# A change to a kernel

A Trainium2 kernel in Tile for eight cores. Each change is traced through the code before it is run; then its result is given, and at the end why.

## The inputs

From the reference program:

~~~python
kernel_name = 'mk_macaron_d1_jaxref_r4_af1aa5'
~~~

The reference program's inputs, by name, type and shape, before any split over the cores:

~~~text
L0_attn_x: bfloat16 [16, 1024, 256]
L0_attn_norm_w: bfloat16 [256]
L0_attn_w_in: bfloat16 [256, 1024]
L0_attn_conv_w: bfloat16 [512, 1, 4]
L0_attn_conv_b: bfloat16 [512]
L0_attn_w_x: bfloat16 [512, 48]
L0_attn_w_dt: bfloat16 [16, 512]
L0_attn_b_dt: bfloat16 [512]
L0_attn_A_log: bfloat16 [512, 16]
L0_attn_D: bfloat16 [512]
L0_attn_w_out: bfloat16 [512, 256]
L0_ffn_w_gate: bfloat16 [704, 256]
L0_ffn_w_up: bfloat16 [704, 256]
L0_ffn_w_down: bfloat16 [256, 704]
~~~

## The kernel

This version passes the check below.

~~~python
from concourse import bass, mybir
F32 = mybir.dt.float32
BF = mybir.dt.bfloat16
U16 = mybir.dt.uint16
I16 = mybir.dt.int16
F16 = mybir.dt.float16
RND = 1.5 * 2.0**32
A = mybir.AluOpType
AF = mybir.ActivationFunctionType
X = mybir.AxisListType.X
G = 4
AHEAD = 1500
CM = (1, 1, 1, 0)
CHUNKS = ((0, 0, 512), (1, 0, 512), (0, 512, 512), (1, 512, 512))
DM = 256
DI = 512
NS = 16
FI = 704
RMS_EPS = 1.1920928955078125e-07
def input_shard_spec():
    return {"L0_attn_x": (("core_a", "core_b", "hbm"), None, None)}
def kernel(tc, ins, outs):
    nc = tc.nc
    v, g_, s, pe = nc.vector, nc.gpsimd, nc.scalar, nc.tensor
    x_in = ins["L0_attn_x"]
    out = outs[0]
    import contextlib
    with contextlib.ExitStack() as st:
        cp = st.enter_context(tc.tile_pool(name="const", bufs=1))
        wp = st.enter_context(tc.tile_pool(name="work", bufs=2))
        ps = st.enter_context(tc.psum_pool(name="ps", bufs=2))
        dr = st.enter_context(tc.tile_pool(name="dr", bufs=2, space=bass.MemoryType.DRAM))
        ident = cp.tile([128, 128], BF, name="ident")
        v.memset(ident[:], 1.0)
        g_.affine_select(out=ident[:], in_=ident[:], compare_op=A.is_equal, fill=0.0, base=0, pattern=[[-1, 128]], channel_multiplier=1)
        mhalf = cp.tile([128, 2, G], F32, name="mhalf")
        v.memset(mhalf[:], -0.5)
        def quant(src, shape3, tag, bufs, ttag=None, stag=None, floor=1e-12, scale_eng=None, norm_eng=None):
            gg, J, B = shape3
            xn = wp.tile([128, gg, J, B], BF, name="xn", tag=tag, bufs=bufs)
            v.tensor_scalar(xn[:].bitcast(U16), src.bitcast(U16), 0x7FFF, None, A.bitwise_and)
            m8 = wp.tile([128, gg, J // 2, B], BF, name="m8", tag=ttag or tag + "t", bufs=4 if ttag else 2)
            v.tensor_tensor(m8[:], xn[:, :, 0:8, :], xn[:, :, 8:16, :], A.max)
            v.tensor_tensor(m8[:, :, 0:4, :], m8[:, :, 0:4, :], m8[:, :, 4:8, :], A.max)
            v.tensor_tensor(m8[:, :, 0:2, :], m8[:, :, 0:2, :], m8[:, :, 2:4, :], A.max)
            sc = wp.tile([128, 3, gg, B], BF, name="sc", tag=stag or tag + "s", bufs=2)
            v.tensor_tensor(sc[:, 0], m8[:, :, 0, :], m8[:, :, 1, :], A.max)
            v.tensor_scalar(sc[:, 1], sc[:, 0], 2.0**14 / 6.0, floor * 2.0**14, A.mult, A.max)
            with nc.allow_low_precision(reason="bf16 scale"):
                v.reciprocal(sc[:, 2], sc[:, 1])
            def bc(t):
                return t.unsqueeze(2).broadcast_to([128, gg, J, B])
            (norm_eng or v).tensor_tensor(xn[:].bitcast(F16), src, bc(sc[:, 2]), A.mult)
            v.tensor_scalar(xn[:].bitcast(I16), xn[:].bitcast(I16), RND, -RND, A.add, A.add)
            (scale_eng or v).tensor_tensor(xn[:], xn[:].bitcast(F16), bc(sc[:, 1]), A.mult)
            return xn
        wgu = cp.tile([128, 2, 2, 16, 44], BF, name="wgu")
        wd = cp.tile([128, 6, 256], BF, name="wd")
        def to_jb(wj, wr, engs):
            for i, e in enumerate(engs):
                o, r_ = wj[:, i, :, :], wr[:, i, :].rearrange("p (b j) -> p j b", j=16)
                (s.copy if e is s else e.tensor_copy)(o, r_)
        raws = {}
        def ffn_load():
            for w, key in enumerate(("L0_ffn_w_gate", "L0_ffn_w_up")):
                wr = wp.tile([128, 6, 256], BF, name="wr", tag="g", bufs=2)
                nc.sync.dma_start(out=wr[:, 0:5, :], in_=ins[key][0:640, :].rearrange("(i p) k -> p i k", p=128))
                nc.sync.dma_start(out=wr[0:64, 5, :], in_=ins[key][640:704, :])
                v.memset(wr[64:128, 5, :], 0.0)
                raws[w] = wr
            wr = wp.tile([128, 2, FI], BF, name="wr2", tag="hb", bufs=2)
            nc.sync.dma_start(out=wr[:], in_=ins["L0_ffn_w_down"][:, :].rearrange("(i p) k -> p i k", p=128))
            raws[2] = wr
        def up_weights(w, engs):
            wj = wp.tile([128, 6, 16, 16], BF, name="wj", tag="ht", bufs=3)
            to_jb(wj, raws[w], engs)
            q = quant(wj[:], (6, 16, 16), "cr", 4, "dg", "qhs")
            qf = q[:].rearrange("p i j b -> p i (j b)")
            for kt in range(2):
                pt = ps.tile([128, 704], BF, name="pt", tag="mm", bufs=2)
                for i in range(6):
                    r = 128 if i < 5 else 64
                    pe.transpose(pt[:, i * 128:i * 128 + r], qf[0:r, i, kt * 128:(kt + 1) * 128], ident[0:r, 0:r])
                s.copy(wgu[:, kt, w].rearrange("k j b -> k b j"), pt[:].rearrange("k (b j) -> k b j", j=16))
        def down_weights():
            wj = wp.tile([128, 2, 16, 44], BF, name="wj2", tag="ht", bufs=3)
            to_jb(wj, raws[2], (s, g_))
            q = quant(wj[:], (2, 16, 44), "cr", 4, "dg", "qhs")
            qf = q[:].rearrange("p i j b -> p i (j b)")
            for i in range(2):
                pt = ps.tile([128, 6, 128], BF, name="pt", tag="bv", bufs=2)
                for f in range(6):
                    r = 128 if f < 5 else 64
                    pe.transpose(pt[0:r, f, :], qf[:, i, f * 128:f * 128 + r], ident[:])
                s.copy(wd[:, 0:5, i * 128:(i + 1) * 128], pt[:, 0:5, :])
                s.copy(wd[0:64, 5, i * 128:(i + 1) * 128], pt[0:64, 5, :])
        state = cp.tile([128, 2, 4, 16], F32, name="state")
        def stats(xt, G, rms=False):
            bs = wp.tile([128, 4, 6], F32, name="bs", tag="bs", bufs=2)
            mv = wp.tile([128, 4, 2], F32, name="mv", tag="mv", bufs=2)
            for g in range(G):
                v.bn_stats(bs[:, g, :], xt[:, g, :])
            for g in range(G):
                v.bn_aggr(mv[:, g, :], bs[:, g, :])
            R = 2 if rms else 1
            rs = wp.tile([128, 2, 4], F32, name="rs", tag="rs", bufs=2)
            nm = wp.tile([128, 2, 4], F32, name="nm", tag="nm", bufs=2)
            v.tensor_scalar(rs[:, 0, 0:G], mv[:, 0:G, 1], 1e-5, None, A.add)
            if rms:
                v.tensor_scalar(rs[:, 1, 0:G], mv[:, 0:G, 1], 1.0 + RMS_EPS, 1e-5 * RMS_EPS, A.mult, A.add)
            g_.tensor_tensor(rs[:, 0:R, 0:G], rs[:, 0:R, 0:G], mhalf[:, 0:R, 0:G], A.pow)
            for r in range(R):
                v.scalar_tensor_tensor(nm[:, r, 0:G], mv[:, 0:G, 0], -1.0, rs[:, r, 0:G], A.mult, A.mult)
            return rs, nm
        def ffn_in(xt, G):
            rs, nm = stats(xt, G)
            xl = wp.tile([128, G, 16, 16], BF, name="xl", tag="xl", bufs=2)
            for g in range(G):
                s.activation(xl[:, g].rearrange("p j b -> p b j"), xt[:, g, :].rearrange("p (b j) -> p b j", j=16), AF.Identity, bias=nm[:, 0, g:g + 1], scale=rs[:, 0, g:g + 1])
            xq = quant(xl[:], (G, 16, 16), "qx", 2)
            xqf = xq[:].rearrange("p g j b -> p g (j b)")
            pt = ps.tile([128, 2, G, 128], BF, name="ptx", tag="tr", bufs=1)
            for k in range(2):
                for g in range(G):
                    pe.transpose(pt[:, k, g, :], xqf[:, g, k * 128:(k + 1) * 128], ident[:])
            xqT = wp.tile([128, 2, G, 128], BF, name="xqT", tag="xqT", bufs=2)
            s.copy(xqT[:], pt[:])
            return xqT
        group_end = []
        def together(acts, first, last):
            if group_end:
                tc.add_manual_dep(first.ins, group_end[-1].ins.name, mybir.DependencyInfo(mybir.DependencyClass.NoSync, mybir.DependencyReason.DATA), reason="groups")
            group_end.append(last)
            for i in acts:
                tc.add_manual_dep(i.ins, last.ins.name, mybir.DependencyInfo(mybir.DependencyClass.Sync, mybir.DependencyReason.DATA), reason="together")
        def ffn_up(xqT, G, alone):
            gu = wp.tile([128, G, 2, 2, 352], BF, name="gu", tag="gu", bufs=1)
            hs = []
            for g in range(G):
                if g % 2 == 0:
                    h = wp.tile([128, 2, 16, 44], BF, name="h", tag="hb", bufs=2)
                    hs.append(h)
                for hh in range(2):
                    pp = ps.tile([128, 2, 512], F32, name="pgu", tag="mm", bufs=2)
                    for w in range(2):
                        for k in range(2):
                            pe.matmul(pp[:, w, 0:352], xqT[:, k, g, :], wgu[:, k, w, hh * 8:hh * 8 + 8, :], start=k == 0, stop=k == 1)
                    if alone:
                        s.activation(gu[:, g, 0, hh], pp[:, 0, 0:352], AF.Silu)
                        v.tensor_tensor(h[:, g % 2, hh * 8:hh * 8 + 8].rearrange("p j b -> p (j b)"), gu[:, g, 0, hh], pp[:, 1, 0:352], A.mult)
                    else:
                        s.copy(gu[:, g, :, hh], pp[:, :, 0:352])
            if not alone:
                gf = gu[:].rearrange("p g w hh c -> p g w (hh c)")
                with tc.high_priority(offset=3 * AHEAD):
                    s.activation(gf[:, :, 0], gf[:, :, 0], AF.Silu)
                for i, h in enumerate(hs):
                    v.tensor_tensor(h[:].rearrange("p g j b -> p g (j b)"), gf[:, 2 * i:2 * i + 2, 0], gf[:, 2 * i:2 * i + 2, 1], A.mult)
            return hs
        def ffn_down(hs, xt, xo, alone, done=None):
            for g2, h in zip(range(0, 2 * len(hs), 2), hs):
                hq = quant(h[:], (2, 16, 44), "qh", 3, scale_eng=v if alone else g_)
                hqf = hq[:].rearrange("p g j b -> p g (j b)")
                po = ps.tile([128, 2, 256], F32, name="po", tag="y" if alone else "mm", bufs=1 if alone else 2)
                for g in range(2):
                    pt = ps.tile([128, 6, 128], BF, name="pth", tag="bv" if alone else "tr", bufs=2 if alone else 1)
                    for f in range(6):
                        r = 128 if f < 5 else 64
                        pe.transpose(pt[0:r, f, :], hqf[:, g, f * 128:f * 128 + r], ident[:])
                    hT = wp.tile([128, 6, 128], BF, name="hT", tag="hT", bufs=2)
                    cpy = v.tensor_copy if alone and g else s.copy
                    cpy(hT[:, 0:5, :], pt[:, 0:5, :])
                    cpy(hT[0:64, 5, :], pt[0:64, 5, :])
                    for f in range(6):
                        r = 128 if f < 5 else 64
                        pe.matmul(po[:, g, :], hT[0:r, f, :], wd[0:r, f, :], start=f == 0, stop=f == 5)
                v.scalar_tensor_tensor(xo[:, g2:g2 + 2, :], po[:], 0.5, xt[:, g2:g2 + 2, :], A.mult, A.add)
                if done is not None:
                    done(g2)
                    done(g2 + 1)
        tails = [cp.tile([128, 2, 3], BF, name=f"tail{i}") for i in range(2)]
        def front(x1, sq, t0, T, first=False):
            G = T // 128
            rs, nm = stats(x1, G, rms=True)
            rs1 = wp.tile([128, 4], F32, name="rs1", tag="rs1", bufs=2)
            v.tensor_scalar(rs1[:, 0:G], rs[:, 0, 0:G], 1.0, None, A.add)
            xn = wp.tile([128, G, 256], BF, name="xnm", tag="xl", bufs=2)
            base = x1
            for g in range(G):
                s.activation(xn[:, g, :], x1[:, g, :], AF.Identity, bias=nm[:, 1, g:g + 1], scale=rs[:, 1, g:g + 1])
            for g in range(G):
                g_.tensor_scalar(base[:, g, :], x1[:, g, :], rs1[:, g:g + 1], nm[:, 0, g:g + 1], A.mult, A.add)
            pt = ps.tile([128, 2, G, 128], BF, name="ptn", tag="tr", bufs=1)
            for k in range(2):
                for g in range(G):
                    pe.transpose(pt[:, k, g, :], xn[:, g, k * 128:(k + 1) * 128], ident[:])
            xnT = wp.tile([128, 2, 3 + T], BF, name="xnT", tag="xnT", bufs=2)
            if t0 == 0:
                g_.memset(xnT[:, :, 0:3], 0.0)
            else:
                g_.tensor_copy(xnT[:, :, 0:3], tails[sq][:])
            s.copy(xnT[:, :, 3:3 + T], pt[:].rearrange("p k g t -> p k (g t)"))
            if t0 + T < 1024:
                g_.tensor_copy(tails[sq][:], xnT[:, :, T:T + 3])
            us, szs, acts, mms = [], [], [], []
            pus = []
            for d2 in range(0, 4, 2):
                pu = ps.tile([128, 2, T], F32, name="pcv", tag="mm", bufs=2)
                for dt in (d2, d2 + 1):
                    for k in range(2):
                        for tap in range(4):
                            mm = pe.matmul(pu[:, dt - d2], wcv[:, k, tap, dt * 128:(dt + 1) * 128], xnT[:, k, tap:tap + T], start=(k == 0 and tap == 0), stop=(k == 1 and tap == 3))
                            mms.append(mm)
                    pus.append(pu[:, dt - d2])
            for dt in range(4):
                u = wp.tile([128, T], BF, name="u", tag="u", bufs=8)
                with tc.high_priority(offset=3 * AHEAD):
                    acts.append(s.activation(u[:], pus[dt], AF.Silu, bias=cbf[:, dt:dt + 1]))
                us.append(u)
            if not first:
                together(acts, mms[0], mms[-1])
            px = ps.tile([48, T], F32, name="px", tag="mm", bufs=2)
            for dt in range(4):
                pe.matmul(px[:], wx[:, dt, :], us[dt][:], start=dt == 0, stop=dt == 3)
            xd = wp.tile([48, T], BF, name="xd", tag="xd", bufs=1)
            s.copy(xd[:], px[:])
            cd = dr.tile([16, T], BF, name="cd", tag="cd", bufs=2)
            nc.sync.dma_start(out=cd[:], in_=xd[32:48, :])
            Cr = []
            for q in range(4):
                cr = wp.tile([128, 4, T], BF, name="cr", tag="cr", bufs=4)
                nc.sync.dma_start(out=cr[:], in_=cd[q * 4:q * 4 + 4, :].unsqueeze(0).broadcast_to([128, 4, T]))
                Cr.append(cr)
            acts, mms = [], []
            pzs = []
            for d2 in range(0, 4, 2):
                pz = ps.tile([128, 2, T], F32, name="pz", tag="mm", bufs=2)
                for dt in (d2, d2 + 1):
                    for k in range(2):
                        mms.append(pe.matmul(pz[:, dt - d2], wz[:, k, dt * 128:(dt + 1) * 128], xnT[:, k, 3:3 + T], start=k == 0, stop=k == 1))
                pzs.append(pz)
            for pz in pzs:
                sz = wp.tile([128, 2, T], BF, name="sz", tag="sz", bufs=4)
                with tc.high_priority(offset=3 * AHEAD):
                    acts.append(s.activation(sz[:], pz[:], AF.Silu))
                szs += [sz[:, 0], sz[:, 1]]
            if not first:
                together(acts, mms[0], mms[-1])
            pb = ps.tile([128, G, 16], F32, name="pb", tag="mm", bufs=2)
            for tt in range(G):
                for dt in range(4):
                    pe.matmul(pb[:, tt, :], us[dt][:, tt * 128:(tt + 1) * 128], wx[:, dt, 16:32], start=dt == 0, stop=dt == 3)
            Bt = wp.tile([128, G, 16], BF, name="Bt", tag="Bt", bufs=2)
            s.copy(Bt[:], pb[:])
            dgs = []
            for q in range(4):
                dg = wp.tile([128, G, 4, 128], BF, name="dg", tag="dg", bufs=4)
                for h in range(0, G, 2):
                    (v if first and q < 2 else g_).tensor_tensor(
                        dg[:, h:h + 2], ident[:].unsqueeze(1).unsqueeze(1).broadcast_to([128, 2, 4, 128]),
                        Bt[:, h:h + 2, q * 4:q * 4 + 4].unsqueeze(3).broadcast_to([128, 2, 4, 128]), A.mult)
                dgs.append(dg)
            dls = []
            vT = wp.tile([128, G, DI], BF, name="vT", tag="vT", bufs=2)
            acts, mms = [], []
            pds = []
            for d2 in range(0, 4, 2):
                pd = ps.tile([128, 2, T], F32, name="pd", tag="mm", bufs=2)
                for dt in (d2, d2 + 1):
                    mms.append(pe.matmul(pd[:, dt - d2], wdt[:, dt * 128:(dt + 1) * 128], xd[0:16, :], start=True, stop=True))
                    pds.append(pd[:, dt - d2])
            for dt in range(4):
                dl = wp.tile([128, T], F32, name="dl", tag="dl", bufs=8)
                with tc.high_priority(offset=3 * AHEAD):
                    acts.append(s.activation(dl[:], pds[dt], AF.Softplus, bias=b2[:, dt:dt + 1]))
                dls.append(dl)
            if not first:
                together(acts, mms[0], mms[-1])
            for dt in range(4):
                vv = wp.tile([128, T], BF, name="vv", tag="vv", bufs=2)
                v.tensor_tensor(vv[:], dls[dt][:], us[dt][:], A.mult)
                pv = ps.tile([128, G, 128], BF, name="pv", tag="tr", bufs=1)
                for tt in range(G):
                    pe.transpose(pv[:, tt, :], vv[:, tt * 128:(tt + 1) * 128], ident[:])
                s.copy(vT[:, :, dt * 128:(dt + 1) * 128], pv[:])
            return dict(us=us, szs=szs, Cr=Cr, dgs=dgs, dls=dls, vT=vT, base=base)
        cm = [0]
        def scan(f, x2, sq, t0, T):
            G = T // 128
            us, szs, Cr, dgs, dls, vT, base = (f[k] for k in ("us", "szs", "Cr", "dgs", "dls", "vT", "base"))
            pend = []
            pys = {}
            def emit_y(after):
                dt, q, gt = pend.pop(0)
                with contextlib.ExitStack() as es:
                    if after is not None:
                        es.enter_context(tc.issue_after(after))
                    if q == 0:
                        pys[dt] = ps.tile([128, T], F32, name="py", tag="y", bufs=1)
                        pe.matmul(pys[dt][:], diagD[:, dt, :], us[dt][:], start=True, stop=False)
                    es.enter_context(tc.high_priority(offset=AHEAD))
                    for i in range(4):
                        pe.matmul(pys[dt][:], ident[:], gt[:, i, :], start=False, stop=(q == 3 and i == 3))
                if q == 3:
                    v.tensor_tensor(szs[dt], szs[dt], pys[dt][:], A.mult)
            for dt in range(4):
                for q in range(4):
                    ht = wp.tile([128, 4, T], BF, name="ht", tag="ht", bufs=3)
                    for i in range(4):
                        n = q * 4 + i
                        dA = wp.tile([128, T], F32, name="dA", tag="dA", bufs=4)
                        s.activation(dA[:], dls[dt][:], AF.Exp, scale=nA[:, dt, n:n + 1])
                        pbv = ps.tile([128, T], F32, name="pbv", tag="bv", bufs=2)
                        with tc.high_priority(offset=AHEAD):
                          for tt in range(G):
                            last = pe.matmul(pbv[:, tt * 128:(tt + 1) * 128], vT[:, tt, dt * 128:(dt + 1) * 128], dgs[q][:, tt, i, :], start=True, stop=True)
                        init = 0.0 if t0 == 0 else state[:, sq, dt, n:n + 1]
                        v.tensor_tensor_scan(ht[:, i, :], dA[:], pbv[:], init, A.mult, A.add)
                        if i == 1 and len(pend) == 2:
                            emit_y(last.ins)
                    if t0 + T < 1024:
                        g_.tensor_copy(state[:, sq, dt, q * 4:q * 4 + 4], ht[:, :, T - 1])
                    gt = wp.tile([128, 4, T], BF, name="gt", tag="g", bufs=2)
                    eng = CM[cm[0] % len(CM)] and g_ or v
                    cm[0] += 1
                    with tc.high_priority(offset=AHEAD if eng is g_ else 0):
                        eng.tensor_tensor(gt[:], ht[:], Cr[q][:], A.mult)
                    pend.append((dt, q, gt))
            while pend:
                emit_y(None)
            for h in range(G // 2):
                po = ps.tile([128, 2, 256], F32, name="pop", tag="mm", bufs=2)
                for i in range(2):
                    tt = h * 2 + i
                    for dt in range(4):
                        pe.matmul(po[:, i, :], szs[dt][:, tt * 128:(tt + 1) * 128], wout[:, dt, :], start=dt == 0, stop=dt == 3)
                v.tensor_tensor(x2[:, h * 2:h * 2 + 2, :], base[:, h * 2:h * 2 + 2, :], po[:], A.add)
        def pre(sq, t0, T, first=False):
            G = T // 128
            xt = wp.tile([128, G, 256], BF, name="xt", tag="xt", bufs=2)
            nc.sync.dma_start(out=xt[:], in_=x_in[sq, t0:t0 + T, :].rearrange("(g p) d -> p g d", p=128))
            x1 = wp.tile([128, G, 256], F32, name="x1", tag="x1", bufs=4)
            if first:
                ffn_load()
                up_weights(0, (s, s, s, s, v, v))
            xqT = ffn_in(xt, G)
            if first:
                up_weights(1, (s, s, s, v, g_, g_))
            hs = ffn_up(xqT, G, first)
            if first:
                down_weights()
            ffn_down(hs, xt, x1, first)
            return x1
        def post(x2, sq, t0, T, last=False):
            G = T // 128
            ot = wp.tile([128, G, 256], BF, name="ot", tag="ot", bufs=1)
            def send(g):
                ov = out[:, t0 + g * 128:t0 + g * 128 + 128, :].rearrange("(r b) p d -> b p r d", b=2)
                ev = wp.tile([128, 8, 256], BF, name="ev", tag="cr" if last else "ev", bufs=4 if last else 1)
                with tc.collective(replica_groups=[list(range(8))], shared_outs=[ev[:]], sems=1) as cc:
                    (recv,) = cc.sems
                    inc = cc.remote_dma_broadcast_einops(ev[:], ot[:, g, :], remote_sem=recv, repeat="R p f -> S p R f")
                    cc.wait_inc(recv, inc, acquire=[ev[:]])
                nc.sync.dma_start(out=ov[sq], in_=ev[:])
            ffn_down(ffn_up(ffn_in(x2, G), G, last), x2, ot, last, send)
        order = CHUNKS
        x1_0 = pre(*order[0], first=True)
        def load(name, shape, src):
            t = cp.tile(shape, BF, name=name)
            nc.sync.dma_start(out=t[:], in_=src)
            return t
        def wload(name, shape, src):
            t = wp.tile(shape, BF, name=name, tag="ht", bufs=3)
            nc.sync.dma_start(out=t[:], in_=src)
            return t
        win = wload("win", [128, 2, 1024], ins["L0_attn_w_in"][:, :].rearrange("(k p) d -> p k d", p=128))
        wout = load("wout", [128, 4, 256], ins["L0_attn_w_out"][:, :].rearrange("(k p) d -> p k d", p=128))
        wx = load("wx", [128, 4, 48], ins["L0_attn_w_x"][:, :].rearrange("(k p) d -> p k d", p=128))
        wdt = load("wdt", [16, 512], ins["L0_attn_w_dt"][:, :])
        alog = load("alog", [128, 4, 16], ins["L0_attn_A_log"][:, :].rearrange("(k p) n -> p k n", p=128))
        nw = load("nw", [128, 2], ins["L0_attn_norm_w"][:].rearrange("(k p) -> p k", p=128))
        cb = load("cb", [128, 4], ins["L0_attn_conv_b"][:].rearrange("(k p) -> p k", p=128))
        bdt = load("bdt", [128, 4], ins["L0_attn_b_dt"][:].rearrange("(k p) -> p k", p=128))
        Dp = load("Dp", [128, 4], ins["L0_attn_D"][:].rearrange("(k p) -> p k", p=128))
        cw = wp.tile([128, 512, 4], BF, name="cw", tag="g", bufs=2)
        nc.sync.dma_start(out=cw[:], in_=ins["L0_attn_conv_w"][:, :, :].rearrange("d o k -> o d k").broadcast_to([128, 512, 4]))
        nwf = cp.tile([128, 2], F32, name="nwf")
        v.tensor_copy(nwf[:], nw[:])
        cbf = cp.tile([128, 4], F32, name="cbf")
        v.tensor_copy(cbf[:], cb[:])
        b2 = cp.tile([128, 4], F32, name="b2")
        v.tensor_scalar(b2[:], bdt[:], 2.0, None, A.mult)
        Df = cp.tile([128, 4], F32, name="Df")
        v.tensor_copy(Df[:], Dp[:])
        nA = cp.tile([128, 4, 16], F32, name="nA")
        s.activation(nA[:], alog[:], AF.Exp)
        v.tensor_scalar(nA[:], nA[:], -1.0, None, A.mult)
        diagD = cp.tile([128, 4, 128], BF, name="diagD")
        for k in range(4):
            v.tensor_scalar(diagD[:, k, :], ident[:], Df[:, k:k + 1], None, A.mult)
        wz = cp.tile([128, 2, 512], BF, name="wz")
        wcv = cp.tile([128, 2, 4, 512], BF, name="wcv")
        for k in range(2):
            v.tensor_scalar(wz[:, k, :], win[:, k, 512:1024], nwf[:, k:k + 1], None, A.mult)
            v.tensor_scalar(win[:, k, 0:512], win[:, k, 0:512], nwf[:, k:k + 1], None, A.mult)
            for tap in range(4):
                g_.tensor_tensor(wcv[:, k, tap, :], win[:, k, 0:512], cw[:, :, tap], A.mult)
        fr = {0: front(x1_0, *order[0], first=True)}
        x1s = {1: pre(*order[1])}
        x2s = {}
        n = len(order)
        for i in range(n):
            if i + 1 < n:
                fr[i + 1] = front(x1s.pop(i + 1), *order[i + 1])
            if i + 2 < n:
                x1s[i + 2] = pre(*order[i + 2])
            if i > 0:
                post(x2s.pop(i - 1), *order[i - 1])
            x2 = fr[i]["base"]
            scan(fr.pop(i), x2, *order[i])
            x2s[i] = x2
        post(x2s.pop(len(order) - 1), *order[-1], last=True)
~~~

## The check

Each version is built for the chip and then run in the instruction-level simulator with its race detector on. The run must end, and the outputs must be finite and agree with the reference within bounds. A version can fail by a data race, a semaphore race, a deadlock, NaN or inf, wrong values, a read of memory that it has not written, or a refusal by the build. The simulator fills memory that was never written with NaN and refuses most reads of bytes that still belong to an earlier tile. Tile gives a tile its slot at its first write; tiles of one tag take their slots in the order in which the code first writes them, while other ready work may be reordered; a deadlock over slots is found when the kernel is built. The race detector takes semaphore waits and drains, with what follows from them, as order. Queue order serves between TensorE's matmuls and transposes, except in the row-tile case below; on another engine it does not order a compute instruction's write after an earlier compute instruction's read, whatever the distance. It also counts as data races, when nothing orders them, two engines on one PSUM bank and 32-partition quadrant, reads included; two matmuls from different row tiles of one tiling mode into one bank and quadrant; and two Pool instructions in which different Q7 cores both read or both write the same 16 partitions, the cores being counted from each operand's start partition. A wait on an engine's compute instruction covers its earlier compute instructions. Most reads of SBUF or PSUM bytes last written under another tensor's name are refused, padding included.

## Change 1, to the kernel above

~~~diff
--- before.py
+++ after.py
@@ -114,11 +114,14 @@
             return rs, nm
         def ffn_in(xt, G):
             rs, nm = stats(xt, G)
+            yield
             xl = wp.tile([128, G, 16, 16], BF, name="xl", tag="xl", bufs=2)
             for g in range(G):
                 s.activation(xl[:, g].rearrange("p j b -> p b j"), xt[:, g, :].rearrange("p (b j) -> p b j", j=16), AF.Identity, bias=nm[:, 0, g:g + 1], scale=rs[:, 0, g:g + 1])
+            yield
             xq = quant(xl[:], (G, 16, 16), "qx", 2)
             xqf = xq[:].rearrange("p g j b -> p g (j b)")
+            yield
             pt = ps.tile([128, 2, G, 128], BF, name="ptx", tag="tr", bufs=1)
             for k in range(2):
                 for g in range(G):
@@ -134,32 +137,39 @@
             for i in acts:
                 tc.add_manual_dep(i.ins, last.ins.name, mybir.DependencyInfo(mybir.DependencyClass.Sync, mybir.DependencyReason.DATA), reason="together")
         def ffn_up(xqT, G, alone):
-            gu = wp.tile([128, G, 2, 2, 352], BF, name="gu", tag="gu", bufs=1)
-            hs = []
+            hs, gus = [], []
             for g in range(G):
                 if g % 2 == 0:
-                    h = wp.tile([128, 2, 16, 44], BF, name="h", tag="hb", bufs=2)
-                    hs.append(h)
+                    gu = wp.tile([128, 2, 2, 2, 352], BF, name="gu", tag="gu", bufs=2)
+                    gus.append(gu)
+                    if alone:
+                        hs.append(wp.tile([128, 2, 16, 44], BF, name="h", tag="hb", bufs=2))
                 for hh in range(2):
                     pp = ps.tile([128, 2, 512], F32, name="pgu", tag="mm", bufs=2)
                     for w in range(2):
                         for k in range(2):
                             pe.matmul(pp[:, w, 0:352], xqT[:, k, g, :], wgu[:, k, w, hh * 8:hh * 8 + 8, :], start=k == 0, stop=k == 1)
                     if alone:
-                        s.activation(gu[:, g, 0, hh], pp[:, 0, 0:352], AF.Silu)
-                        v.tensor_tensor(h[:, g % 2, hh * 8:hh * 8 + 8].rearrange("p j b -> p (j b)"), gu[:, g, 0, hh], pp[:, 1, 0:352], A.mult)
+                        s.activation(gu[:, g % 2, 0, hh], pp[:, 0, 0:352], AF.Silu)
+                        v.tensor_tensor(hs[-1][:, g % 2, hh * 8:hh * 8 + 8].rearrange("p j b -> p (j b)"), gu[:, g % 2, 0, hh], pp[:, 1, 0:352], A.mult)
                     else:
-                        s.copy(gu[:, g, :, hh], pp[:, :, 0:352])
+                        evac = s.copy(gu[:, g % 2, :, hh], pp[:, :, 0:352])
             if not alone:
-                gf = gu[:].rearrange("p g w hh c -> p g w (hh c)")
-                with tc.high_priority(offset=3 * AHEAD):
-                    s.activation(gf[:, :, 0], gf[:, :, 0], AF.Silu)
-                for i, h in enumerate(hs):
-                    v.tensor_tensor(h[:].rearrange("p g j b -> p g (j b)"), gf[:, 2 * i:2 * i + 2, 0], gf[:, 2 * i:2 * i + 2, 1], A.mult)
+                gfs = [gu[:].rearrange("p g w hh c -> p g w (hh c)") for gu in gus]
+                for gf in gfs:
+                    with tc.high_priority(offset=3 * AHEAD):
+                        i = s.activation(gf[:, :, 0], gf[:, :, 0], AF.Silu)
+                    tc.add_manual_dep(i.ins, evac.ins.name, mybir.DependencyInfo(mybir.DependencyClass.NoSync, mybir.DependencyReason.DATA), reason="one load")
+                for gf in gfs:
+                    h = wp.tile([128, 2, 16, 44], BF, name="h", tag="hb", bufs=2)
+                    v.tensor_tensor(h[:].rearrange("p g j b -> p g (j b)"), gf[:, :, 0], gf[:, :, 1], A.mult)
+                    hs.append(h)
+            yield
             return hs
         def ffn_down(hs, xt, xo, alone, done=None):
             for g2, h in zip(range(0, 2 * len(hs), 2), hs):
                 hq = quant(h[:], (2, 16, 44), "qh", 3, scale_eng=v if alone else g_)
+                yield
                 hqf = hq[:].rearrange("p g j b -> p g (j b)")
                 po = ps.tile([128, 2, 256], F32, name="po", tag="y" if alone else "mm", bufs=1 if alone else 2)
                 for g in range(2):
@@ -178,10 +188,12 @@
                 if done is not None:
                     done(g2)
                     done(g2 + 1)
+                yield
         tails = [cp.tile([128, 2, 3], BF, name=f"tail{i}") for i in range(2)]
         def front(x1, sq, t0, T, first=False):
             G = T // 128
             rs, nm = stats(x1, G, rms=True)
+            yield
             rs1 = wp.tile([128, 4], F32, name="rs1", tag="rs1", bufs=2)
             v.tensor_scalar(rs1[:, 0:G], rs[:, 0, 0:G], 1.0, None, A.add)
             xn = wp.tile([128, G, 256], BF, name="xnm", tag="xl", bufs=2)
@@ -190,6 +202,7 @@
                 s.activation(xn[:, g, :], x1[:, g, :], AF.Identity, bias=nm[:, 1, g:g + 1], scale=rs[:, 1, g:g + 1])
             for g in range(G):
                 g_.tensor_scalar(base[:, g, :], x1[:, g, :], rs1[:, g:g + 1], nm[:, 0, g:g + 1], A.mult, A.add)
+            yield
             pt = ps.tile([128, 2, G, 128], BF, name="ptn", tag="tr", bufs=1)
             for k in range(2):
                 for g in range(G):
@@ -202,6 +215,7 @@
             s.copy(xnT[:, :, 3:3 + T], pt[:].rearrange("p k g t -> p k (g t)"))
             if t0 + T < 1024:
                 g_.tensor_copy(tails[sq][:], xnT[:, :, T:T + 3])
+            yield
             us, szs, acts, mms = [], [], [], []
             pus = []
             for d2 in range(0, 4, 2):
@@ -219,6 +233,7 @@
                 us.append(u)
             if not first:
                 together(acts, mms[0], mms[-1])
+            yield
             px = ps.tile([48, T], F32, name="px", tag="mm", bufs=2)
             for dt in range(4):
                 pe.matmul(px[:], wx[:, dt, :], us[dt][:], start=dt == 0, stop=dt == 3)
@@ -232,6 +247,7 @@
                 nc.sync.dma_start(out=cr[:], in_=cd[q * 4:q * 4 + 4, :].unsqueeze(0).broadcast_to([128, 4, T]))
                 Cr.append(cr)
             acts, mms = [], []
+            yield
             pzs = []
             for d2 in range(0, 4, 2):
                 pz = ps.tile([128, 2, T], F32, name="pz", tag="mm", bufs=2)
@@ -263,6 +279,7 @@
             dls = []
             vT = wp.tile([128, G, DI], BF, name="vT", tag="vT", bufs=2)
             acts, mms = [], []
+            yield
             pds = []
             for d2 in range(0, 4, 2):
                 pd = ps.tile([128, 2, T], F32, name="pd", tag="mm", bufs=2)
@@ -277,6 +294,7 @@
             if not first:
                 together(acts, mms[0], mms[-1])
             for dt in range(4):
+                yield
                 vv = wp.tile([128, T], BF, name="vv", tag="vv", bufs=2)
                 v.tensor_tensor(vv[:], dls[dt][:], us[dt][:], A.mult)
                 pv = ps.tile([128, G, 128], BF, name="pv", tag="tr", bufs=1)
@@ -329,7 +347,7 @@
             while pend:
                 emit_y(None)
             for h in range(G // 2):
-                po = ps.tile([128, 2, 256], F32, name="pop", tag="mm", bufs=2)
+                po = ps.tile([128, 2, 256], F32, name="pop", tag="y", bufs=1)
                 for i in range(2):
                     tt = h * 2 + i
                     for dt in range(4):
@@ -343,13 +361,13 @@
             if first:
                 ffn_load()
                 up_weights(0, (s, s, s, s, v, v))
-            xqT = ffn_in(xt, G)
+            xqT = yield from ffn_in(xt, G)
             if first:
                 up_weights(1, (s, s, s, v, g_, g_))
-            hs = ffn_up(xqT, G, first)
+            hs = yield from ffn_up(xqT, G, first)
             if first:
                 down_weights()
-            ffn_down(hs, xt, x1, first)
+            yield from ffn_down(hs, xt, x1, first)
             return x1
         def post(x2, sq, t0, T, last=False):
             G = T // 128
@@ -362,9 +380,21 @@
                     inc = cc.remote_dma_broadcast_einops(ev[:], ot[:, g, :], remote_sem=recv, repeat="R p f -> S p R f")
                     cc.wait_inc(recv, inc, acquire=[ev[:]])
                 nc.sync.dma_start(out=ov[sq], in_=ev[:])
-            ffn_down(ffn_up(ffn_in(x2, G), G, last), x2, ot, last, send)
+            xqT = yield from ffn_in(x2, G)
+            hs = yield from ffn_up(xqT, G, last)
+            yield from ffn_down(hs, x2, ot, last, send)
+        def weave(*gens):
+            res, live = [None] * len(gens), dict(enumerate(gens))
+            while live:
+                for i, gen in list(live.items()):
+                    try:
+                        next(gen)
+                    except StopIteration as e:
+                        res[i] = e.value
+                        del live[i]
+            return res
         order = CHUNKS
-        x1_0 = pre(*order[0], first=True)
+        (x1_0,) = weave(pre(*order[0], first=True))
         def load(name, shape, src):
             t = cp.tile(shape, BF, name=name)
             nc.sync.dma_start(out=t[:], in_=src)
@@ -405,18 +435,21 @@
             v.tensor_scalar(win[:, k, 0:512], win[:, k, 0:512], nwf[:, k:k + 1], None, A.mult)
             for tap in range(4):
                 g_.tensor_tensor(wcv[:, k, tap, :], win[:, k, 0:512], cw[:, :, tap], A.mult)
-        fr = {0: front(x1_0, *order[0], first=True)}
-        x1s = {1: pre(*order[1])}
+        fr = dict(enumerate(weave(front(x1_0, *order[0], first=True))))
+        x1s = dict(enumerate(weave(pre(*order[1])), 1))
         x2s = {}
         n = len(order)
         for i in range(n):
+            todo = []
             if i + 1 < n:
-                fr[i + 1] = front(x1s.pop(i + 1), *order[i + 1])
+                todo.append((fr, i + 1, front(x1s.pop(i + 1), *order[i + 1])))
+            if i > 0:
+                todo.append((x2s, None, post(x2s.pop(i - 1), *order[i - 1])))
             if i + 2 < n:
-                x1s[i + 2] = pre(*order[i + 2])
-            if i > 0:
-                post(x2s.pop(i - 1), *order[i - 1])
+                todo.append((x1s, i + 2, pre(*order[i + 2])))
+            for (where, key, _), r in zip(todo, weave(*(t[2] for t in todo))):
+                where[key] = r
             x2 = fr[i]["base"]
             scan(fr.pop(i), x2, *order[i])
             x2s[i] = x2
-        post(x2s.pop(len(order) - 1), *order[-1], last=True)
+        weave(post(x2s.pop(n - 1), *order[-1], last=True))
~~~

### Trace

1. Hunks in order.
 - `ffn_in`: three `yield`s, after stats, after the xl activations and after quant.
 - `ffn_up`: one `gu` of [128,4,2,2,352], bufs=1, becomes two of [128,2,2,2,352], bufs=2. `h` is made late when not alone. Each Silu gets a NoSync edge to the last `evac`. One yield.
 - `ffn_down`: two yields per pair.
 - `front`: yields after stats, base, tails, conv and Cr, before pd, and in the vv loop.
 - `scan`: `pop` moves from tag mm to tag y, bufs=1.
 - `pre`/`post`: become generators through `yield from`.
 - `weave`: round-robin driver. The main loop weaves front(i+1), post(i-1) and pre(i+2).

2. Python plumbing. `post(x2s.pop(i - 1), ...)` and `front(x1s.pop(i + 1), ...)` evaluate their arguments when the generator is made. At i=0 x1s holds {1}, and the weave stores 2; at i=1 key 2 is popped and 3 stored. At i=3 only post(2) is woven. post returns None into `x2s[None]`, which nothing reads. `res[i] = e.value` carries front's dict and pre's x1. No `with` block spans a yield, so no priority or collective context leaks into another generator. Closed.

3. Shapes in ffn_up. G=4: g=0,1 use gus[0], g=2,3 use gus[1], indexed `g % 2`. `evac` writes gu[:, g%2, :, hh] = [128,2,352] from pp[:, :, 0:352]. gf[:, :, 0] is [128,2,704], matching h as [128,2,704]. When alone, only w=0 of gu is written and only that is read, and `evac` is not touched. Space: old 4*2*2*352*2 = 11264 bytes; new 2*5632 = 11264. No growth.

4. PSUM. `pop` is [128,2,256] F32 = 2 KiB, as py's [128,512] F32 is. mm takes 2×2 banks, tr 1, bv 2, y 1: 8 banks still. Order on y: four py in scan(i), each released after `v.tensor_tensor(szs[dt], szs[dt], pys[dt][:], A.mult)`, then pop h=0, pop h=1, each released by the x2 add. The last post's po on y comes after scan(3). No tile waits for a later one.

5. Does the NoSync edge make a cycle? Silu of gf0 must follow the evac of g=3, hh=1, which writes gus[1]. That needs a second gu slot, and there are two. The previous call's gu tiles are freed by its own h mults. The argument order follows `together`: dependant first, then the name it follows. Both are ScalarE instructions. The RAW on gu is an ordinary tracked access. Closed.

6. Rounds for i=1: front(2), post(0), pre(3). R1: three sets of rs/nm with bufs=2. Pre's rs takes front's or post's slot, and front's rs is last read in R2, later in the code. Can that lock? Front's R2 readers (`rs1`, the xn activations, base) need an xl slot and an rs1 slot, both taken before pre's R2. They are ready without pre's rs, so they may be scheduled ahead. The original also reads a tile after its slot's next tile is called: front(i+1) writes cr before scan(i), which reads the old Cr, is traced. So the release follows all accessors and the dependence is acyclic.

7. Tag xl, bufs=2: R2 order is xnm, post's xl, pre's xl. The third waits for front's transposes in R3, which need only tr, or for post's quant in R3. Order on tr: ptn (R3), ptx post, ptx pre (R4), pth in R6, then pv and pth mixed from R8. Each is evacuated by a copy into xnT, xqT, hT or vT. vT has two slots, and vT(i+1) needs vT(i-1), freed by scan(i-1), which is earlier code. No cycle.

8. Tag hb, bufs=2: in R4 post writes h0,h1; pre's h0,h1 follow. Pre's h0 needs post's h0 consumed by the R5 quant; pre's h1 needs post's h1 consumed in R7 or pre's h0 consumed by pre's R5 quant. Tag qh (3), qht and qhs (2 each) are ordered post q0, pre q0, post q1, pre q1. Suspicion: post q1 must come after pre q0, which needs pre h0, while pre h1 needs post q1 or pre q0. Chain: post q0 → pre h0 → pre q0 → post q1, and pre q0 or post q1 → pre h1 → pre q1. Pre h0 also needs both pre gu tiles evacuated, which needs post h0 and h1 written, not quantised. Pre q1 needs post q0's slot, released by the R6 transposes. The chain runs one way.

9. Tag mm, bufs=2. R4: pcv0, pcv1, post's 8 pgu, pre's 8 pgu. R5: px. R6: pz0, pz1, pb, post po, pre po. R7: pd0, pd1. Both tiles of a `together` group are adjacent in one step, so waiting for `mms[-1]` needs exactly the two slots. Pre's pgu evacs wait for post's gu mults, which use no mm. Pre po at R6 needs pre q0, which needs post q0 and not pd. R8's po tiles need q1, reached in step 8. No cycle.

10. Tiles awaiting scan(i): front(i+1)'s cr and dg, all four slots of each held for scan(i). Does scan(i) allocate behind them? Its tags are ht, dA, bv, g, y, and with pop off mm none is shared with a middle weave. dl and u (8), sz (4) and vT (2) hold two fronts, so scan(i-1) frees what front(i+1) needs. The cross-weave chain stays forward.

11. Data order. x1 has four tiles in four slots, so base/x2 is never overwritten early; post's stats read x2 after scan(i-1)'s add through tracked accesses. tails[sq] is written and read only in front, and fronts are still traced in the same sequence. xn and xl have equal size and are fully written before being read. rs row 1 is written only with rms and read only there.

12. Collectives: `send` is unchanged in body and order, and every core traces the same order. ot and ev keep their bufs outside the last post. In the last post ev on cr follows scan(3), so Cr can be freed.

13. Weighing. No new engine or memory pairing appears, bytes and banks are unchanged, and every read has its writer. The riskiest new access is pre's third rs/xl/hb tile waiting on a generator that resumes later in the trace; it closes because the holder's readers (R2, R3, R5, R7) need nothing from the waiter beyond the forward chain of step 8, and because `tag="y"` removes scan from the mm order. The forecast is that it passes, with a slot deadlock as the residual risk.

Verdict before the run: it passes the check (chance of passing: 77 in 100).

### Result

The version passed the check.

## Why change 1 passed

A near version deadlocked:

~~~text
concourse.bass_interp.DeadlockException: Deadlock detected!
Tile pgu_2233 (needed by I-2234, InstMatmult from kernel.py::151) is waiting for a slot of tag 'mm' of pool 'ps' (bufs=2); all of that tag's slots are held by pgu_2220, pgu_2226.
Tile gu_2219 (needed by I-2225, InstTensorCopy from kernel.py::156) is waiting for a slot of tag 'gu' (without tag= or offset=, a tile's tag is its name) of pool 'work' (bufs=2); all of that tag's slots are held by gu_2095, gu_2119.
If the tiles on a line above must be live at the same time, raise bufs= for their tag or give some of them another tag.
[cut]
~~~

From that version to this one:

~~~diff
--- before.py
+++ after.py
@@ -155,5 +155,4 @@
                     else:
                         evac = s.copy(gu[:, g % 2, :, hh], pp[:, :, 0:352])
-                yield
             if not alone:
                 gfs = [gu[:].rearrange("p g w hh c -> p g w (hh c)") for gu in gus]
@@ -166,5 +165,5 @@
                     v.tensor_tensor(h[:].rearrange("p g j b -> p g (j b)"), gf[:, :, 0], gf[:, :, 1], A.mult)
                     hs.append(h)
-                yield
+            yield
             return hs
         def ffn_down(hs, xt, xo, alone, done=None):
~~~

The place most easily broken is `gu`, tag of two slots, filled by the woven `post` and `pre`. Each of their `ffn_up` calls that is not `alone` needs both slots at once: the added edge makes every Silu follow `evac`, the last copy, which writes the second `gu`, and a `gu` is released only after its Silu and its `h` multiply.

What keeps it right is that no `yield` stands between the first write of `gu` and the last multiply. So the first writes run as two of `post`, then two of `pre`, and `post`'s pair can be released without anything of `pre`.

The near version had a `yield` inside `for g in range(G):`. The order then becomes `post` gu0, `pre` gu0, `post` gu1. The message shows that state: `gu_2219`, needed by copy I-2225, waits while `gu_2095` and `gu_2119` hold both slots. These are the first `gu` of `post` and of `pre`: the 23 numbers between them are the rest of `post`'s step for `g` = 0 (two `pgu`, eight matmuls, two copies) and `pre`'s `ptx`, eight transposes, `xqT` and its copy. Neither can be released, since its Silu must follow a copy into a second `gu`. The `mm` line follows from it: `pgu_2220` and `pgu_2226` await evacuation into `gu_2219`.

The rule, first writes of a tag in code order, is the tool's; the edge is in the code. The deadlock was found at build, so nothing reached a chip.

The trace in hindsight. Step 5 decided it: it follows the edge to "a second gu slot, and there are two" and notes that the earlier call's tiles are freed by its own multiplies; step 9 adds that `pre`'s copies wait for `post`'s multiplies. Neither names the condition on which both rest, that `ffn_up` yields only after its last multiply. Step 13 ranks the rs, xl and hb tiles as riskiest, whereas the near version's build stopped on `gu`. The result settles the slot doubts of steps 6 to 10 for this build.

To carry over. When generators sharing a tag are woven, and one needs all of the tag's slots before it can release any, check that no `yield` lies between its first write of those tiles and their last use.
